# A change to a kernel

A Trainium2 kernel in raw Bass for eight cores. Each change is traced through the code before it is run; then its result is given, and at the end why.

## The inputs

From the reference program:

~~~python
kernel_name = 'mk_macaron_d1_jaxref_1024_81f2fd'
~~~

The reference program's inputs, by name, type and shape, before any split over the cores:

~~~text
L0_attn_hidden_states: float32 [8, 2048, 1024]
L0_attn_Wq: float32 [1024, 1024]
L0_attn_Wk: float32 [1024, 1024]
L0_attn_Wv: float32 [1024, 1024]
L0_attn_Wg1: float32 [128, 1024]
L0_attn_Wg2: float32 [1024, 128]
L0_attn_g_norm_weight: float32 [1024]
L0_attn_Wo: float32 [1024, 1024]
L0_ffn_q_w: float32 [1024, 1024]
L0_ffn_k_w: float32 [1024, 1024]
L0_ffn_v_w: float32 [64, 1024, 128]
L0_ffn_o_w: float32 [64, 128, 1024]
L0_ffn_sel_v_w: float32 [64, 1024]
L0_ffn_sel_o_w: float32 [64, 1024]
L0_ffn_route_scale: float32 [1]
~~~

## The kernel

This version passes the check below. Parts that the changes do not touch are left out, as marked.

~~~python
import contextlib
import numpy as np
import concourse.bass as bass
import concourse.mybir as mybir
from concourse.bass_utils import run_bass_kernel_spmd
F32 = mybir.dt.float32
BF16 = mybir.dt.bfloat16
AF = mybir.ActivationFunctionType
ALU = mybir.AluOpType
AX = mybir.AxisListType
T = 2048
D = 1024
H = 8
E = 8
NT = 16
ND = 8
NCH = 16
EPS_LN = 1e-5
EPS_GLA = 1e-5
SCALE_FFN = float(1.0 / np.sqrt(128.0))
SCALE_GLA = float(128.0 ** -0.5)
NEG_BIG = -1.0e30
class Signal:
    def __init__(self, handle, step):
        self.handle = handle
        self.step = step
        self.n = 0
    def on(self, instruction):
        instruction.then_inc(self.handle, self.step)
        self.n += 1
        return self.n
class Engine:
    def __init__(self, engine):
        self.e = engine
        self.past = {}
    def wait_ge(self, signal, count):
        if count > self.past.get(id(signal), 0):
            self.past[id(signal)] = count
            self.e.wait_ge(signal.handle, count * signal.step)
    def wait_bank(self, freed, bank):
        if bank in freed:
            self.wait_ge(*freed[bank])
COMPUTE_SIGNALS = (
    "cast",
    "ln_var", "ln_veps", "ln_lg", "ln_rstd", "ln_half", "ln_nmr", "ln_xst", "ln_tp", "ln_xn",
    "sel_ps", "sel_ev", "sig", "g_m1", "g_eq1", "g_mk", "g_m2", "g_f", "g_ge", "g_gp",
    "vgate", "ogate",
# ... lines 48 to 55 left out
DMA_SIGNALS = ("ident_in", "const_in", "stg0", "stg1", "gsc0", "gsc1", "gbc", "y_out")
class Pieces:
    def __init__(self):
        self.all = []
        self.groups = {}
    def add(self, name, pieces):
        first = len(self.all)
        for source, dest in pieces:
            self.all.append((source, dest))
        self.groups[name] = (first, len(self.all))
    def last(self, name):
        return self.groups[name][1]
def head_slices(din_t, dst, dst0, h):
    out = []
    for g in range(2):
        v = din_t.ap().rearrange("p (c j) -> p c j", c=ND)
        out.append((v[:, g * 4:(g + 1) * 4, h * 128:(h + 1) * 128],
                    dst[:, dst0 + g * 512:dst0 + (g + 1) * 512].rearrange("p (c j) -> p c j", c=4)))
    return out
def columns(din_t, col0, ncols, dst, dst0):
    return [(din_t.ap()[:, col0 + i * 512:col0 + (i + 1) * 512],
             dst[:, dst0 + i * 512:dst0 + (i + 1) * 512]) for i in range(ncols // 512)]
NSL = H * 4
SPLIT = NSL - 4
def prologue_groups(g):
    return [("sel", g), ("k", 0, g), ("q", 0, g)]
def lead_groups():
    return [("v", 0, i, eg) for i in range(2) for eg in range(2)]
# ... lines 84 to 123 left out
def final_groups():
    for j in range(5, 8):
        yield ("o", NSL - 2, j)
    yield ("den", NSL - 1)
    yield ("ctx", NSL - 1)
    for j in range(8):
        yield ("o", NSL - 1, j)
def bank_numbers():
    banks = {}
    for group in ([g for k in range(4) for g in prologue_groups(k)] + lead_groups()
                  + [g for n in range(NSL) for _, g in slot_groups(n)]
                  + list(final_groups())):
        if group[0] not in ("ctx", "gate"):
            banks[group] = len(banks) % 4
    return banks
NU = 16
def build_program():
    nc = bass.Bass("TRN2", target_bir_lowering=False)
    din = {}
    def inp(name, shape, dtype=F32):
        din[name] = nc.dram_tensor(name, list(shape), dtype, kind="ExternalInput")
# ... lines 145 to 153 left out
    gsc = nc.dram_tensor("gsc", [2 * 4 * 64, 512], BF16)
    y = nc.dram_tensor("y", [128, NT * D], F32, kind="ExternalOutput")
    stk = contextlib.ExitStack()
    def sb(name, part, free, dt):
        return stk.enter_context(nc.sbuf_tensor(name, [part, free], dt))
    def psr(name, part, free, dt):
        return stk.enter_context(nc.psum_tensor(name, [part, free], dt))
    with stk:
        X = sb("X", 128, NT * D, F32)
        XN = sb("XN", 128, ND * T, BF16)
        ARN = sb("ARN", 128, 16384, BF16)
        WA = sb("WA", 128, 8192, BF16)
        WB = sb("WB", 128, 8192, BF16)
        QKW = sb("QKW", 128, 2048, BF16)
        STG = sb("STG", 128, 1024, F32)
        QH = sb("QH", 128, T, BF16)
        KH = sb("KH", 128, T, BF16)
        VH = sb("VH", 128, T, BF16)
        U1 = sb("U1", 128, T, F32)
        EXPT = sb("EXPT", 128, 1024, BF16)
        CTXH = sb("CTXH", 128, 1024, BF16)
        GTM = sb("GTM", 128, NT * 64, F32)
        GOTM = sb("GOTM", 128, NT * 64, BF16)
        GFMH = sb("GFMH", 128, 1024, BF16)
        SCR = sb("SCR", 128, 512, F32)
        SC2 = sb("SC2", 128, 512, F32)
        LNS = sb("LNS", 128, 64, F32)
        IDT = sb("IDT", 128, 128, BF16)
        TRIU = sb("TRIU", 128, 128, BF16)
        ONESB = sb("ONESB", 128, 128, BF16)
        ONESF = sb("ONESF", 128, 128, F32)
        VACC = sb("VACC", 128, 256, F32)
        CTXN = sb("CTXN", 128, 512, BF16)
        ROUTE = sb("ROUTE", 128, 1, F32)
        GNW = sb("GNW", 128, ND, F32)
        PSP = psr("psp", 128, 2048, F32)
        PSB = [PSP[:, i * 512:(i + 1) * 512] for i in range(4)] + [
            psr("psb4", 128, 512, F32)[:, :], psr("psb5", 128, 512, F32)[:, :]]
        PBB = [psr(f"pbb{i}", 128, 1024, BF16) for i in range(2)]
# ... lines 193 to 195 left out
        S.x_in = [Signal(stk.enter_context(nc.semaphore(f"x_in{i}")), 16) for i in range(NT)]
        (S.cast, S.ln_var, S.ln_veps, S.ln_lg, S.ln_rstd, S.ln_half, S.ln_nmr, S.ln_xst, S.ln_tp,
# ... lines 198 to 206 left out
         S.wo_ps, S.wo_add) = (
            Signal(stk.enter_context(nc.semaphore(n)), 1) for n in COMPUTE_SIGNALS)
        S.ident_in, S.const_in, S.stg0, S.stg1, S.gsc0, S.gsc1, S.gbc, S.y_out = (
            Signal(stk.enter_context(nc.semaphore(n)), 16) for n in DMA_SIGNALS)
        S.stg = (S.stg0, S.stg1)
        S.gsc = (S.gsc0, S.gsc1)
        def gla_weights(idx):
            hp, kind = idx // 3, idx % 3
            slot = (idx % 4) * 2048
            if kind < 2:
                src = din[("wk_t", "wq_t")[kind]]
                return (head_slices(src, WA, slot, 2 * hp) + head_slices(src, WA, slot + 1024, 2 * hp + 1))
            src = din["wv_t"].ap().rearrange("p (c j) -> p c j", c=ND)
            return [(src[:, 2 * g:2 * g + 2, hp * 256:(hp + 1) * 256],
                     WA[:, slot + g * 512:slot + (g + 1) * 512].rearrange("p (c j) -> p c j", c=2))
                    for g in range(4)]
        def big_buffer(f, item):
            return (WA[:, :], WB[:, :], ARN[:, 8192:16384])[(item + f) % 3]
        def value_weights(f, h):
            return big_buffer(f, 2 * h - 2 if h else -1)
        def output_weights(f, h):
            return ARN[:, 8192:16384] if (f, h) == (0, 7) else big_buffer(f, 2 * h + 1)
        def value_pieces(f, h):
            return [p for dc in range(ND)
                    for p in columns(din["fv"], dc * H * D + h * 1024, 1024, value_weights(f, h), dc * 1024)]
        def output_pieces(f, h):
            return columns(din["fo"], h * 8192, 8192, output_weights(f, h), 0)
        def head_pieces(h):
            return head_slices(din["fq_t"], QKW, 0, h) + head_slices(din["fk_t"], QKW, 1024, h)
        def slot_loads(f, n):
# ... lines 237 to 248 left out
            elif q4 < 3:
                if h + 2 < H:
                    out.append((("fv0", "fv1")[q4 - 1], f, h + 2))
                elif f == 0 and h + 1 == H:
                    out += [("gw", 2 * q4 - 2), ("gw", 2 * q4 - 1)]
            elif h + 1 < H:
# ... lines 255 to 258 left out
        FSEL = GFMH
# ... lines 260 to 272 left out
            contents["gw", idx] = gla_weights(idx)
        early = ((("fsel", 0), ("qk", 0, 0), ("fv0", 0, 0), ("fv1", 0, 0)),
                 (("fv0", 1, 0), ("fv1", 1, 0), ("qk", 1, 0), ("fsel", 1)))
        P = Pieces()
        for f in range(2):
            for name in early[f]:
                P.add(name, contents[name])
            for n in range(NSL):
                for name in slot_loads(f, n):
                    P.add(name, contents[name])
            if f == 0:
                P.add("wo1", contents["wo1"])
                for idx in range(4, 12):
                    P.add(("gw", idx), contents["gw", idx])
        BANK = bank_numbers()
        def FH(f, h):
            return f * H + h
        def FHQ(f, h, q4):
            return (f * H + h) * 4 + q4
        def GW(hp, kind):
            return ((hp * 3 + kind) % 4) * 2048
        def QS(u, z):
            return QH[:, (u % 2) * 1024 + z * 512:(u % 2) * 1024 + (z + 1) * 512]
        def EK(u, z):
            return (EXPT, CTXH)[u % 2][:, z * 512:(z + 1) * 512]
        def VS(u, i):
            return VH[:, (u % 2) * 1024 + i * 256:(u % 2) * 1024 + (i + 1) * 256]
        def KF(z):
            return U1[:, z * 512:(z + 1) * 512]
        def ZF(z):
            return U1[:, 1024 + z * 512:1024 + (z + 1) * 512]
        def CARRY(z):
            return LNS[:, z:z + 1]
        GNWS = LNS[:, 8:16]
        SSQ = LNS[:, 16:32]
        INV = LNS[:, 32:48]
        GB = (SCR, SC2)
        GTB = GTM[:, :].bitcast(BF16)
        def PTM(z):
            return GTB[:, z * 512:(z + 1) * 512]
        KTT = GTB[:, 1024:2048]
        def SQ(z):
            return GOTM[:, z * 512:(z + 1) * 512]
        def SPB(c):
            return GFMH[:, (c % 2) * 256:(c % 2 + 1) * 256]
        BA = PSB[0:2]
        BSC = PSB[2:4]
        BO = PSB[4:6]
        BKT = PBB[0]
        BST = PBB[1][:, :].bitcast(F32)
        def ES(r):
            return (EXPT[:, 0:512], EXPT[:, 512:1024], CTXH[:, 0:512], CTXH[:, 512:1024])[r % 4]
        UB = U1[:, :].bitcast(BF16)
        LNT = (VH[:, 0:1024], VH[:, 1024:2048], EXPT, CTXH)
        GSCR = ARN[:, 0:4096].bitcast(F32)
        GCTX = ARN[:, 0:4096]
        GBC = ARN[:, 4096:8192]
        RDEN = GOTM[:, :].bitcast(F32)
        DEN = (SCR, SC2)
        BS = PSB[4:6]
        BCTX = (PBB[0][:, :].bitcast(F32), PBB[1][:, :].bitcast(F32))
        def KHB(h):
            return KH[:, :] if h % 2 == 0 else UB[:, 2048:4096]
        def VHB(h):
            return VH[:, :] if h % 2 == 0 else UB[:, 0:2048]
        def QK0(f, wi, g):
            return f * 8 + 2 * g + 1 - wi
        def QKN(f, h, wi, g):
            return (f * (H - 1) + h - 1) * 8 + (1 - wi) * 4 + g
        def SL(f, n):
            return f * NSL + n
        def UZ(u, z):
            return u * 2 + z
        def den_count(f, n, t2):
            done = f * (SPLIT * 15 + (NSL - SPLIT) * 7)
            if n < SPLIT:
                return done + n * 15 + t2
            return done + SPLIT * 15 + (n - SPLIT) * 7 + t2 // 2
        def odd_count(f, n, t2):
            return (f * (NSL - SPLIT) + n - SPLIT) * 8 + (t2 - 1) // 2
        def ODD(n):
            return KH[:, (n % 2) * 1024:(n % 2 + 1) * 1024].bitcast(F32)
        def wait_summed(engine, f, n, t2):
            if n < 0:
                engine.wait_ge(S.den, den_count(f - 1, NSL, 0))
            elif n < SPLIT or t2 % 2 == 0:
                engine.wait_ge(S.den, den_count(f, n, max(1 + n // SPLIT, t2)))
            else:
                engine.wait_ge(S.odd, odd_count(f, n, max(3, t2)))
        def sp_program(e):
            sp = Engine(e)
            def load_x(i):
                S.x_in[i].on(sp.e.dma_start(X[:, i * D:(i + 1) * D], din["x"].ap()[:, i * D:(i + 1) * D]))
# ... lines 366 to 373 left out
        def pool_program(e):
            gp = Engine(e)
            def cast_piece(p):
                gp.wait_ge(S.stg[p % 2], p // 2 + 1)
                S.cast.on(gp.e.tensor_copy(P.all[p][1], STG[:, (p % 2) * 512:(p % 2 + 1) * 512]))
            def cast(name):
                for p in range(*P.groups[name]):
                    cast_piece(p)
            def wait_free(name):
                kind = name[0] if isinstance(name, tuple) else name
                if kind == "fv0":
# ... lines 385 to 389 left out
                    else:
                        gp.wait_ge(S.o_ps, FHQ(name[1], h - 1, 3) * 8 + 8)
                elif kind == "fo0" and name[2] == 0:
                    gp.wait_ge(S.wo_ps, 32 * name[1])
                elif kind == "fo0":
# ... lines 395 to 418 left out
            for f in range(2):
                if f == 1:
                    gp.wait_ge(S.vp_ps, NU * 2)
                    cast(("fv0", 1, 0))
                    cast(("fv1", 1, 0))
                    gp.wait_ge(S.gp_ps, NU * 2)
                    cast(("qk", 1, 0))
                    gp.wait_ge(S.oc_ps, NU * 2)
                    gp.wait_ge(S.spb, NU * 4)
                    cast(("fsel", 1))
                else:
# ... lines 430 to 449 left out
        def pe_program(e):
            pe = Engine(e)
            freed = {}
            def mm(out, lhsT, rhs, start, stop):
                return pe.e.matmul(out, lhsT, rhs, start=start, stop=stop, skip_group_check=True)
            def norm_tile(ln, i):
                pe.wait_ge(S.ident_in, 1)
                pe.wait_ge(S.ln_xst, ln * NT + i + 1)
                pe.wait_bank(freed, ("t", i % 2))
                for dc in range(ND):
                    last = pe.e.transpose(PBB[i % 2][:, dc * 128:(dc + 1) * 128],
                                          LNT[i % 4][:, dc * 128:(dc + 1) * 128],
                                          IDT[:, :])
                S.ln_tp.on(last)
                freed[("t", i % 2)] = (S.ln_xn, ln * NT + i + 1)
            def select_gates(f, g):
                b = BANK["sel", g]
# ... lines 467 to 518 left out
            def output_group(f, n, j):
                b = BANK["o", n, j]
                tl, dh = j // 2, j % 2
                w = output_weights(f, n // 4)
                pe.wait_ge(S.gctx, SL(f, n) * 4 + tl + 1)
                pe.wait_ge(S.cast, P.last(("fo1", f, n // 4)))
                pe.wait_bank(freed, b)
                for x in range(E):
                    last = mm(PSB[b], GCTX[:, x * 512 + tl * 128:x * 512 + (tl + 1) * 128],
                              w[:, x * 1024 + dh * 512:x * 1024 + (dh + 1) * 512], x == 0, x == E - 1)
                S.o_ps.on(last)
                freed[b] = (S.o_ev, SL(f, n) * 8 + j + 1)
            def group(f, g):
                if g[0] == "sel":
                    select_gates(f, g[1])
                elif g[0] in ("q", "k"):
                    head_group(f, "qk".index(g[0]), g[1], g[2])
                elif g[0] == "v":
                    expert_group(f, g[1], g[2], g[3])
                elif g[0] == "gt":
                    gate_transposes(f, g[1])
                elif g[0] == "den":
                    denominators(f, g[1])
                elif g[0] == "o":
                    output_group(f, g[1], g[2])
            def scores(f, r):
                n, t2 = r // NT, r % NT
                h, q4 = n // 4, n % 4
                if h == 0:
                    pe.wait_ge(S.qk0_ev, QK0(f, 1, t2 // 4) + 1)
                    pe.wait_ge(S.qk0_ev, QK0(f, 0, q4) + 1)
                else:
                    pe.wait_ge(S.qk_ev, QKN(f, h, 1, t2 // 4) + 1)
                    pe.wait_ge(S.qk_ev, QKN(f, h, 0, q4) + 1)
                pe.wait_bank(freed, 4 + r % 2)
                S.s_ps.on(mm(BS[r % 2], KHB(h)[:, t2 * 128:(t2 + 1) * 128],
                             QH[:, q4 * 512:(q4 + 1) * 512], True, True))
                freed[4 + r % 2] = (S.es, f * NSL * NT + r + 1)
            def context(f, r):
                n, t2 = r // NT, r % NT
                h = n // 4
                pe.wait_ge(S.es, f * NSL * NT + r + 1)
                pe.wait_ge(S.vh, FH(f, h) * NT + t2 + 1)
                if t2 == 0:
                    pe.wait_bank(freed, ("t", n % 2))
                last = mm(BCTX[n % 2], VHB(h)[:, t2 * 128:(t2 + 1) * 128], ES(r), t2 == 0, t2 == NT - 1)
                if t2 == NT - 1:
                    S.ctx_ps.on(last)
                    freed[("t", n % 2)] = (S.cs, SL(f, n) + 1)
            def ffn(f):
                for i in range(NT):
                    norm_tile(2 * f, i)
                    if i >= 4 and i % 4 < 3:
                        group(f, prologue_groups(i // 4 - 1)[i % 4])
                for g in prologue_groups(3) + lead_groups():
                    group(f, g)
                scores(f, 0)
                scores(f, 1)
                for n in range(NSL):
                    placed = slot_groups(n)
                    for t2 in range(NT):
                        r = n * NT + t2
                        if r + 2 < NSL * NT:
                            scores(f, r + 2)
                        for at, g in placed:
                            if at == t2:
                                group(f, g)
                        context(f, r)
                for g in final_groups():
                    group(f, g)
            def key_group(u, z):
                hp, q4 = u // 4, u % 4
                pe.wait_ge(S.cast, P.last(("gw", hp * 3)))
                pe.wait_bank(freed, z)
                w0 = GW(hp, 0) + z * 1024
                for dc in range(ND):
                    last = mm(BA[z], WA[:, w0 + dc * 128:w0 + (dc + 1) * 128],
                              XN[:, dc * T + q4 * 512:dc * T + (q4 + 1) * 512], dc == 0, dc == ND - 1)
                S.kp_ps.on(last)
                freed[z] = (S.ke, UZ(u, z) + 1)
            def query_group(u, z):
                hp, q4 = u // 4, u % 4
                pe.wait_ge(S.cast, P.last(("gw", hp * 3 + 1)))
                pe.wait_bank(freed, z)
                w0 = GW(hp, 1) + z * 1024
                for dc in range(ND):
                    last = mm(BA[z], WA[:, w0 + dc * 128:w0 + (dc + 1) * 128],
                              XN[:, dc * T + q4 * 512:dc * T + (q4 + 1) * 512], dc == 0, dc == ND - 1)
                S.qp_ps.on(last)
                freed[z] = (S.pq_ev, UZ(u, z) + 1)
            def value_group(u, g):
                hp, q4 = u // 4, u % 4
                pe.wait_ge(S.cast, P.last(("gw", hp * 3 + 2)))
                pe.wait_bank(freed, 2 + g)
                w0 = GW(hp, 2)
                for tl in range(2):
                    t0 = q4 * 512 + (2 * g + tl) * 128
                    for dc in range(ND):
                        last = mm(BSC[g][:, tl * 256:(tl + 1) * 256], XN[:, dc * T + t0:dc * T + t0 + 128],
                                  WA[:, w0 + dc * 256:w0 + (dc + 1) * 256], dc == 0, dc == ND - 1)
                S.vp_ps.on(last)
                freed[2 + g] = (S.vev, UZ(u, g) + 1)
            def gate_group(u, z):
                hp, q4 = u // 4, u % 4
                h = 2 * hp + z
                pe.wait_ge(S.cast, P.last("wg2"))
                pe.wait_ge(S.g1_ev, q4 + 1)
                pe.wait_bank(freed, z)
                S.gp_ps.on(mm(BA[z], QKW[:, 1024 + h * 128:1024 + (h + 1) * 128],
                              G1[:, q4 * 512:(q4 + 1) * 512], True, True))
                freed[z] = (S.gb, UZ(u, z) + 1)
# ... lines 630 to 646 left out
            def chunk(u, j):
                first = u % 4 == 0 and j == 0
                c = slice(j * 128, (j + 1) * 128)
                for z in range(2):
# ... lines 651 to 657 left out
                        pe.wait_ge(S.spb, u * 4 + j)
                        last = mm(BO[z][:, c], SPB(u * 4 + j - 1)[:, zc], QS(u, z)[:, c], False, True)
                    if j == 3:
                        S.oc_ps.on(last)
                        freed[4 + z] = (S.sqb, UZ(u, z) + 1)
                pe.wait_ge(S.ktt, u + 1)
                if first:
                    pe.wait_bank(freed, ("t", 1))
                for z in range(2):
                    zc = slice(z * 128, (z + 1) * 128)
                    last = mm(BST[:, zc], KTT[:, (z * 4 + j) * 128:(z * 4 + j + 1) * 128],
                              VS(u, j)[:, zc], first and z == 0, True)
                S.st_ps.on(last)
                freed[("t", 1)] = (S.spb, u * 4 + j + 1)
            def squares(u):
                pe.wait_bank(freed, 2)
                for j in range(4):
                    for z in range(2):
                        pe.wait_ge(S.sqb, UZ(u, z) + 1)
                        last = mm(BSC[0][:, j:j + 1], SQ(z)[:, j * 128:(j + 1) * 128], ONESB[:, 0:1],
                                  j == 0 and z == 0, True)
                S.sq_ps.on(last)
                freed[2] = (S.ssq, u + 1)
            def output_job(i, dh):
                n = i * 2 + dh
                pe.wait_ge(S.og, UZ(12 + i // 4, 1) + 1)
                pe.wait_ge(S.cast, P.last("wo1"))
                pe.wait_bank(freed, n % 4)
                for hh in range(H):
                    last = mm(PSB[n % 4], ARN[:, hh * T + i * 128:hh * T + (i + 1) * 128],
                              WB[:, hh * 1024 + dh * 512:hh * 1024 + (dh + 1) * 512], hh == 0, hh == H - 1)
                S.wo_ps.on(last)
                freed[n % 4] = (S.wo_add, n + 1)
            def gla():
                pe.wait_ge(S.cast, P.last("wg1"))
                for i in range(6):
                    norm_tile(1, i)
                for g in range(4):
                    for i in range(4 * g + 6, min(4 * g + 10, NT)):
                        norm_tile(1, i)
                    pe.wait_ge(S.ln_xn, NT + 4 * g + 4)
                    pe.wait_bank(freed, g % 2)
                    for dc in range(ND):
                        last = mm(BA[g % 2], QKW[:, dc * 128:(dc + 1) * 128],
                                  XN[:, dc * T + g * 512:dc * T + (g + 1) * 512], dc == 0, dc == ND - 1)
                    S.g1_ps.on(last)
                    freed[g % 2] = (S.g1_ev, g + 1)
                for z in range(2):
                    key_group(0, z)
                for z in range(2):
                    query_group(0, z)
                for g in range(2):
                    value_group(0, g)
                for u in range(NU):
                    more = u + 1 < NU
                    for z in range(2):
                        gate_group(u, z)
                    chunk_scores(u)
                    if more:
                        key_group(u + 1, 0)
                    chunk(u, 0)
                    if more:
                        key_group(u + 1, 1)
                    chunk(u, 1)
                    if u > 0:
                        squares(u - 1)
                    if more:
                        query_group(u + 1, 0)
                    chunk(u, 2)
                    if more:
                        query_group(u + 1, 1)
                    chunk(u, 3)
                    if more:
                        for g in range(2):
                            value_group(u + 1, g)
                for i in range(NT):
                    if i == 4:
                        squares(NU - 1)
                    for dh in range(2):
                        output_job(i, dh)
            ffn(0)
            gla()
            ffn(1)
        def act_program(e):
            act = Engine(e)
            def normalize_tile(ln, i):
                act.wait_ge(S.ln_nmr, ln * 4 + i // 4 + 1)
                act.wait_ge(S.ln_tp, ln * NT + (i - 3 if i > 3 else 0))
                S.ln_xst.on(act.e.activation(LNT[i % 4][:, :], X[:, i * D:(i + 1) * D],
                                             AF.Identity, bias=LNS[:, 32 + i:33 + i],
                                             scale=LNS[:, 48 + i:49 + i]))
            def deviation(ln, g):
                i0 = 4 * g
                rstd = LNS[:, 48 + i0:52 + i0]
                act.wait_ge(S.ln_veps, ln * 4 + g + 1)
                S.ln_lg.on(act.e.activation(rstd, rstd, AF.Ln))
                act.wait_ge(S.ln_lg, ln * 4 + g + 1)
                S.ln_rstd.on(act.e.activation(rstd, rstd, AF.Exp, scale=-0.5))
                act.wait_ge(S.ln_rstd, ln * 4 + g + 1)
            def evict_group(f, g):
                act.wait_ge(S.sel_ps, f * 4 + g + 1)
                S.sel_ev.on(act.e.copy(
                    U1[:, :].rearrange("p (s x) -> p s x", s=2)[:, :, g * 256:(g + 1) * 256].rearrange(
                        "p s (t c) -> p t s c", t=4),
                    PSB[BANK["sel", g]].rearrange("p (t s c) -> p t s c", t=4, s=2)))
                for wi in (1, 0):
                    act.wait_ge(S.qk_ps, f * H * 8 + 2 * g + 2 - wi)
                    S.qk0_ev.on(act.e.copy((QH, KH)[wi][:, g * 512:(g + 1) * 512],
                                           PSB[BANK["qk"[wi], 0, g]]))
            def sigmoid(f, k):
                act.wait_ge(S.sel_ev, f * 4 + 2 * k + 2)
                logits = U1[:, :].rearrange("p (s x) -> p s x", s=2)[:, :, k * 512:(k + 1) * 512]
                S.sig.on(act.e.activation(logits, logits, AF.Sigmoid))
            def reciprocal_denominators(f, n):
                act.wait_ge(S.dn_ps, SL(f, n) + 1)
                act.wait_ge(S.cs, SL(f, n))
                S.lden.on(act.e.activation(RDEN, PSB[BANK["den", n]], AF.Ln))
                act.wait_ge(S.lden, SL(f, n) + 1)
                S.rden.on(act.e.activation(RDEN, RDEN, AF.Exp, scale=-1.0))
            def store_gates(f, g):
                act.wait_ge(S.gt_ev, f * 4 + g + 1)
                row = (f * 4 + g) * 64
                S.gsc[g % 2].on(act.e.dma_start(gsc.ap()[row:row + 64, :],
                                                GFMH[0:64, (g % 2) * 512:(g % 2 + 1) * 512]))
            def spread_gates(f, n):
                h, q4 = n // 4, n % 4
                act.wait_ge(S.gsc[q4 % 2], f * 2 + q4 // 2 + 1)
                act.wait_ge(S.gctx, SL(f, n) * 4)
                row = (f * 4 + q4) * 64 + h * 8
                run = gsc.ap()[row:row + 8, :].rearrange("x t -> (x t)")
                S.gbc.on(act.e.dma_start(GBC, run.partition_broadcast(128)))
            def ffn(f):
                for g in range(4):
                    deviation(2 * f, g)
                    normalize_tile(2 * f, 4 * g)
                    normalize_tile(2 * f, 4 * g + 1)
                    if g > 1:
                        evict_group(f, g - 2)
                    normalize_tile(2 * f, 4 * g + 2)
                    normalize_tile(2 * f, 4 * g + 3)
                sigmoid(f, 0)
                evict_group(f, 2)
                evict_group(f, 3)
                sigmoid(f, 1)
                for n in range(NSL):
                    for t2 in range(NT):
                        r = SL(f, n) * NT + t2
                        act.wait_ge(S.s_ps, r + 1)
                        if t2 >= 4:
                            wait_summed(act, f, n, t2 - 4)
                        else:
                            wait_summed(act, f, n - 1, t2 + 12)
                        S.es.on(act.e.activation(ES(r), BS[r % 2], AF.Exp, scale=SCALE_FFN))
                        if t2 == 4 and n > 0:
                            reciprocal_denominators(f, n - 1)
                        if n == 0 and t2 in (11, 12):
                            store_gates(f, t2 - 11)
                        if n == 1 and t2 in (1, 2):
                            store_gates(f, t2 + 1)
                        if t2 == (8 if n else 13):
                            spread_gates(f, n)
                reciprocal_denominators(f, NSL - 1)
            def front(u):
                for z in range(2):
                    act.wait_ge(S.kp_ps, UZ(u, z) + 1)
                    act.wait_ge(S.kcp, UZ(u - 1, z) + 1)
                    act.wait_ge(S.ksc, UZ(u - 1, z) + 1)
                    S.ke.on(act.e.activation(KF(z), BA[z], AF.Exp))
                for z in range(2):
                    act.wait_ge(S.kcy, UZ(u, z) + 1)
                    S.klz.on(act.e.activation(ZF(z), ZF(z), AF.Ln))
                for z in range(2):
                    act.wait_ge(S.klz, UZ(u, z) + 1)
                    S.kiz.on(act.e.activation(ZF(z), ZF(z), AF.Exp, scale=-1.0))
            def inverse(q4):
                act.wait_ge(S.iv, q4 + 1)
                S.ivl.on(act.e.activation(INV[:, q4 * 4:(q4 + 1) * 4], INV[:, q4 * 4:(q4 + 1) * 4], AF.Ln))
                act.wait_ge(S.ivl, q4 + 1)
                S.inv.on(act.e.activation(INV[:, q4 * 4:(q4 + 1) * 4], INV[:, q4 * 4:(q4 + 1) * 4],
                                          AF.Exp, scale=-0.5))
            def queries(u):
                for z in range(2):
                    act.wait_ge(S.qp_ps, UZ(u, z) + 1)
                    S.pq_ev.on(act.e.activation(QS(u, z), BA[z], AF.Silu))
            def gla():
                for g in range(4):
                    deviation(1, g)
                    for i in range(4 * g, 4 * g + 4):
                        normalize_tile(1, i)
                front(0)
                queries(0)
                for u in range(NU):
                    for z in range(2):
                        act.wait_ge(S.gp_ps, UZ(u, z) + 1)
                        act.wait_ge(S.og, UZ(u - 1, z) + 1)
                        S.gb.on(act.e.activation(GB[z][:, 0:512], BA[z], AF.Silu))
                    if u + 1 < NU:
                        front(u + 1)
                    if u >= 13:
                        inverse(u - 13)
                    if u + 1 < NU:
                        queries(u + 1)
                    for z in range(2):
                        act.wait_ge(S.oc_ps, UZ(u, z) + 1)
                        act.wait_ge(S.og, UZ(u, z) + 1)
                        act.wait_ge(S.sq_ps, u)
                        S.sqb.on(act.e.activation(SQ(z), BO[z], AF.Square, scale=SCALE_GLA))
                inverse(3)
            S.ident_in.on(act.e.dma_start(IDT[:, :], din["ident"].ap()))
            for i in (0, 2, 4, 5, 6, 7, 8, 10, 12, 14):
                S.x_in[i].on(act.e.dma_start(X[:, i * D:(i + 1) * D], din["x"].ap()[:, i * D:(i + 1) * D]))
            for nm, dst in (("triu", TRIU), ("onesb", ONESB), ("onesf", ONESF),
                            ("route", ROUTE), ("gnw", GNW)):
                S.const_in.on(act.e.dma_start(dst[:, :], din[nm].ap()))
            ffn(0)
            gla()
            ffn(1)
            for i in range(NT):
                q4, tl = i // 4, i % 4
                act.wait_ge(S.o_ev, FHQ(1, H - 1, q4) * 8 + tl * 2 + 2)
                S.y_out.on(act.e.dma_start(y.ap()[:, i * D:(i + 1) * D], X[:, i * D:(i + 1) * D]))
            act.wait_ge(S.y_out, NT)
        def dve_program(e):
            dve = Engine(e)
            v = dve.e
            def statistics(ln, i):
                if ln == 0:
                    dve.wait_ge(S.x_in[i], 1)
                elif ln == 1:
                    dve.wait_ge(S.o_ev, FHQ(0, H - 1, i // 4) * 8 + (i % 4) * 2 + 2)
                else:
                    dve.wait_ge(S.wo_add, 2 * i + 2)
                st = SCR[:, (i % 2) * 12:(i % 2) * 12 + 12]
                dve.wait_ge(S.ln_var, ln * NT + i - 1)
                v.bn_stats(st[:, 0:6], X[:, i * D:i * D + 512])
                n = S.ln_half.on(v.bn_stats(st[:, 6:12], X[:, i * D + 512:(i + 1) * D]))
                dve.wait_ge(S.ln_half, n)
                S.ln_var.on(v.bn_aggr(LNS[:, 2 * i:2 * i + 2], st))
            def variance(ln, g):
                i0 = 4 * g
                mv = LNS[:, 2 * i0:2 * i0 + 8].rearrange("p (i k) -> p i k", k=2)
                rstd = LNS[:, 48 + i0:52 + i0].rearrange("p (i k) -> p i k", k=1)
                dve.wait_ge(S.ln_var, ln * NT + i0 + 4)
                S.ln_veps.on(v.tensor_scalar(rstd, mv[:, :, 1:2], EPS_LN, None, ALU.add))
            def shift(ln, g):
                i0 = 4 * g
                mv = LNS[:, 2 * i0:2 * i0 + 8].rearrange("p (i k) -> p i k", k=2)
                nmr = LNS[:, 32 + i0:36 + i0].rearrange("p (i k) -> p i k", k=1)
                rstd = LNS[:, 48 + i0:52 + i0].rearrange("p (i k) -> p i k", k=1)
                dve.wait_ge(S.ln_rstd, ln * 4 + g + 1)
                S.ln_nmr.on(v.scalar_tensor_tensor(nmr, mv[:, :, 0:1], -1.0, rstd, ALU.mult, ALU.mult))
            def place_tile(ln, i):
                dve.wait_ge(S.ln_tp, ln * NT + i + 1)
                dst = XN.ap().rearrange("p (c t) -> p c t", c=ND)[:, :, i * 128:(i + 1) * 128]
                S.ln_xn.on(v.tensor_copy(dst, PBB[i % 2].ap().rearrange("p (c q) -> p c q", c=ND)))
            def layernorm(ln):
                for i in range(4):
                    statistics(ln, i)
                variance(ln, 0)
                shift(ln, 0)
                for g in range(4):
                    for k in range(4):
                        if g < 3:
                            statistics(ln, 4 * g + 4 + k)
                        place_tile(ln, 4 * g + k)
                    if g < 3:
                        variance(ln, g + 1)
                        shift(ln, g + 1)
            def gates(f, half, k):
                done, to = ((S.vgate, GTM), (S.ogate, GOTM))[half]
                dve.wait_ge(S.sig, f * 2 + k + 1)
                if f == 0 and half == 0 and k == 0:
                    dve.wait_ge(S.const_in, 5)
                p, mk, ge = (b[:, :].rearrange("p (g e) -> p g e", e=8) for b in (
                    U1[:, half * 1024 + k * 512:half * 1024 + (k + 1) * 512], GSCR[:, 0:512], GSCR[:, 512:1024]))
                m1, m2, w = (SC2[:, j * 64:(j + 1) * 64] for j in range(3))
                m13, m23, w3 = (m.rearrange("p (g o) -> p g o", o=1) for m in (m1, m2, w))
                dve.wait_ge(S.g_m1, S.g_m1.on(v.reduce_max(m13, p, AX.X)))
                dve.wait_ge(S.g_eq1, S.g_eq1.on(
                    v.tensor_tensor(mk, p, m13.to_broadcast([128, 64, 8]), ALU.is_equal)))
                dve.wait_ge(S.g_mk, S.g_mk.on(
                    v.scalar_tensor_tensor(mk, mk, NEG_BIG, p, ALU.mult, ALU.add)))
                dve.wait_ge(S.g_m2, S.g_m2.on(v.reduce_max(m23, mk, AX.X)))
                dve.wait_ge(S.g_f, S.g_f.on(v.tensor_tensor(w, m1, m2, ALU.add)))
                dve.wait_ge(S.g_ge, S.g_ge.on(
                    v.tensor_tensor(ge, p, m23.to_broadcast([128, 64, 8]), ALU.is_ge)))
                dve.wait_ge(S.g_f, S.g_f.on(v.tensor_scalar(w, w, 1e-9, None, ALU.max)))
                n = S.g_gp.on(v.tensor_tensor(ge, ge, p, ALU.mult))
                dve.wait_ge(S.g_f, S.g_f.on(v.reciprocal(w, w)))
                dve.wait_ge(S.g_f, S.g_f.on(
                    v.tensor_tensor(w, w, ROUTE[:, 0:1].to_broadcast([128, 64]), ALU.mult)))
                dve.wait_ge(S.g_gp, n)
                done.on(v.tensor_tensor(to[:, k * 512:(k + 1) * 512].rearrange("p (g e) -> p g e", e=8), ge,
                                        w3.to_broadcast([128, 64, 8]), ALU.mult))
            def evict_gates(f, g):
                dve.wait_ge(S.gt_ps, f * 4 + g + 1)
                dve.wait_ge(S.gsc[g % 2], f * 2 + g // 2)
                S.gt_ev.on(v.tensor_copy(GFMH[0:64, (g % 2) * 512:(g % 2 + 1) * 512],
                                         PSB[BANK["gt", g]].bitcast(BF16)[0:64, 0:512]))
            def evict_head(f, wi, h, g):
                dve.wait_ge(S.qk_ps, FH(f, h) * 8 + (1 - wi) * 4 + g + 1)
                dst = QH[:, :] if wi == 0 else KHB(h)
                if wi == 0:
                    dve.wait_ge(S.s_ps, (SL(f, (h - 1) * 4 + g) + 1) * NT)
                S.qk_ev.on(v.tensor_copy(dst[:, g * 512:(g + 1) * 512], PSB[BANK["qk"[wi], h, g]]))
            def value_tile(f, h, i):
                n = (FH(f, h) * NT + i) * 8
                vacc = (VACC[:, 0:128], VACC[:, 128:256])
                dve.wait_ge(S.vh, FH(f, h) * NT + i)
                dve.wait_ge(S.vgate, f * 2 + i // 8 + 1)
# ... lines 968 to 980 left out
            def gated_context(f, n):
                m = SL(f, n)
                dve.wait_ge(S.rden, m + 1)
                dve.wait_ge(S.ctx_ps, m + 1)
                dve.wait_ge(S.gctx, m * 4)
                S.cs.on(v.tensor_tensor(CTXN[:, :], BCTX[n % 2], RDEN, ALU.mult))
                dve.wait_ge(S.cs, m + 1)
                dve.wait_ge(S.gbc, m + 1)
                dve.wait_ge(S.o_ps, m * 8)
            def gate_context(tl):
                c = slice(tl * 128, (tl + 1) * 128)
                S.gctx.on(v.tensor_tensor(
                    GCTX.rearrange("p (x t) -> p x t", x=E)[:, :, c],
                    CTXN[:, c].rearrange("p (o t) -> p o t", o=1).to_broadcast([128, E, 128]),
                    GBC.rearrange("p (x t) -> p x t", x=E)[:, :, c], ALU.mult))
            def add_odd(f, n, t2):
                r = SL(f, n) * NT + t2
                dve.wait_ge(S.es, r + 1)
                if t2 == 3:
                    dve.wait_ge(S.dn_ps, SL(f, n) - 1)
                    S.odd.on(v.tensor_tensor(ODD(n), ES(r - 2), ES(r), ALU.add))
                else:
                    dve.wait_ge(S.odd, odd_count(f, n, t2) - 1)
                    S.odd.on(v.tensor_tensor(ODD(n), ODD(n), ES(r), ALU.add))
            def join_sums(f, n):
                dve.wait_ge(S.den, den_count(f, n, 14))
                dve.wait_ge(S.odd, odd_count(f, n, 15))
                S.odd.on(v.tensor_tensor(ODD(n), ODD(n), DEN[n % 2][:, 0:512], ALU.add))
            def out_add(f, n, j):
                ti, dh = (n % 4) * 4 + j // 2, j % 2
                dve.wait_ge(S.o_ps, SL(f, n) * 8 + j + 1)
                x = X[:, ti * D + dh * 512:ti * D + (dh + 1) * 512]
                S.o_ev.on(v.scalar_tensor_tensor(x, PSB[BANK["o", n, j]], 0.5, x, ALU.mult, ALU.add))
            def group(f, g):
                if g[0] == "gate":
                    gates(f, g[1], g[2])
                elif g[0] in ("q", "k"):
                    evict_head(f, "qk".index(g[0]), g[1], g[2])
                elif g[0] == "v" and g[3] == 1:
                    value_tile(f, g[1], g[2])
                elif g[0] == "gt":
                    evict_gates(f, g[1])
                elif g[0] == "ctx":
                    gated_context(f, g[1])
                    if g[1] < SPLIT:
                        for tl in range(4):
                            gate_context(tl)
                elif g[0] == "o":
                    out_add(f, g[1], g[2])
            def ffn(f):
                layernorm(2 * f)
                gates(f, 0, 0)
                for g in lead_groups():
                    group(f, g)
                for n in range(SPLIT):
                    for _, g in slot_groups(n):
                        group(f, g)
                for n in range(SPLIT, NSL):
                    placed = slot_groups(n)
                    for t2 in range(NT):
                        for at, g in placed:
                            if at == t2:
                                group(f, g)
                        if t2 % 2 and t2 > 1:
                            add_odd(f, n, t2)
                        if n > SPLIT and 4 <= t2 < 8:
                            gate_context(t2 - 4)
                    join_sums(f, n)
                for g in final_groups():
                    group(f, g)
                    if g[0] == "ctx":
                        for tl in range(4):
                            gate_context(tl)
# ... lines 1054 to 1059 left out
                                              CARRY(z) if u % 4 else 0.0, ALU.mult, ALU.add))
                S.kcp.on(v.tensor_copy(EK(u, z), KF(z)))
                dve.wait_ge(S.ksc, UZ(u, z) + 1)
                S.kcy.on(v.tensor_copy(CARRY(z), ZF(z)[:, 511:512]))
            def normalize_query(u, z):
                dve.wait_ge(S.kiz, UZ(u, z) + 1)
                dve.wait_ge(S.pq_ev, UZ(u, z) + 1)
                S.qm.on(v.tensor_tensor(QS(u, z), QS(u, z), ZF(z), ALU.mult))
            def evict_values(u, g):
                dve.wait_ge(S.vp_ps, UZ(u, g) + 1)
                S.vev.on(v.tensor_copy(VH[:, (u % 2) * 1024 + g * 512:(u % 2) * 1024 + (g + 1) * 512], BSC[g]))
            def state_copy(u, j):
                dve.wait_ge(S.st_ps, u * 4 + j + 1)
                S.spb.on(v.tensor_copy(SPB(u * 4 + j), BST[:, 0:256]))
            def sum_squares(u):
                hp, q4 = u // 4, u % 4
                ssq = SSQ[:, q4 * 4:(q4 + 1) * 4]
                dve.wait_ge(S.sq_ps, u + 1)
                if hp == 0:
                    S.ssq.on(v.tensor_copy(ssq, BSC[0][:, 0:4]))
                else:
                    dve.wait_ge(S.ssq, u - 3)
                    S.ssq.on(v.tensor_tensor(ssq, ssq, BSC[0][:, 0:4], ALU.add))
                if hp == 3:
                    dve.wait_ge(S.ssq, u + 1)
                    S.iv.on(v.tensor_scalar(INV[:, q4 * 4:(q4 + 1) * 4], ssq, 1.0 / D, EPS_GLA,
                                            ALU.mult, ALU.add))
            def output_add(i, dh):
                n = i * 2 + dh
                dve.wait_ge(S.wo_ps, n + 1)
                dve.wait_ge(S.inv, i // 4 + 1)
                x = X[:, i * D + dh * 512:i * D + (dh + 1) * 512]
                S.wo_add.on(v.scalar_tensor_tensor(x, PSB[n % 4], INV[:, i:i + 1], x, ALU.mult, ALU.add))
            def gla():
                layernorm(1)
                dve.wait_ge(S.ln_xn, 2 * NT)
                S.gnws.on(v.tensor_scalar(GNWS, GNW[:, :], SCALE_GLA, None, ALU.mult))
                for g in range(4):
                    dve.wait_ge(S.g1_ps, g + 1)
                    S.g1_ev.on(v.tensor_copy(G1[:, g * 512:(g + 1) * 512], BA[g % 2]))
                for z in range(2):
                    scan(0, z)
                for z in range(2):
                    normalize_query(0, z)
                for g in range(2):
                    evict_values(0, g)
                for u in range(NU):
                    more = u + 1 < NU
                    dve.wait_ge(S.kt_ps, u + 1)
                    S.ktt.on(v.tensor_copy(KTT, BKT[:, :]))
                    for z in range(2):
                        dve.wait_ge(S.sc_ps, UZ(u, z) + 1)
                        S.ptm.on(v.tensor_tensor(
                            PTM(z).rearrange("p (j t) -> p j t", j=4),
                            BSC[z].rearrange("p (j t) -> p j t", j=4),
                            TRIU[:, :].rearrange("p (o t) -> p o t", o=1).to_broadcast([128, 4, 128]), ALU.mult))
                    state_copy(u, 0)
                    if more:
                        scan(u + 1, 0)
                    state_copy(u, 1)
                    if more:
                        scan(u + 1, 1)
                    if u > 0:
                        sum_squares(u - 1)
                    state_copy(u, 2)
                    state_copy(u, 3)
                    for z in range(2):
                        h = (u // 4) * 2 + z
                        o = ARN[:, h * T + (u % 4) * 512:h * T + (u % 4 + 1) * 512]
                        dve.wait_ge(S.oc_ps, UZ(u, z) + 1)
                        dve.wait_ge(S.gb, UZ(u, z) + 1)
                        dve.wait_ge(S.gnws, 1)
                        S.og.on(v.scalar_tensor_tensor(o, BO[z], GNWS[:, h:h + 1], GB[z][:, 0:512],
                                                       ALU.mult, ALU.mult))
                    if more:
                        evict_values(u + 1, 0)
                        for z in range(2):
                            normalize_query(u + 1, z)
                        evict_values(u + 1, 1)
                for i in range(NT):
                    if i == 4:
                        sum_squares(NU - 1)
                    for dh in range(2):
                        output_add(i, dh)
            ffn(0)
            gla()
            ffn(1)
        with nc.Block() as blk:
            @blk.tensor
            def _(t):
                pe_program(t)
            @blk.vector
            def _(v):
                dve_program(v)
            @blk.scalar
            def _(s):
                act_program(s)
            @blk.gpsimd
            def _(g):
                pool_program(g)
            @blk.sync
            def _(s):
                sp_program(s)
    return nc
def _prep_host(inputs):
    import ml_dtypes
    f = np.ascontiguousarray
    x = np.asarray(inputs["L0_attn_hidden_states"], dtype=np.float32)
    def fm_w(wt):
        w = np.asarray(wt, dtype=np.float32).T
        din_, dout = w.shape
        return f(w.reshape(din_ // 128, 128, dout).transpose(1, 0, 2).reshape(128, -1))
    shared = {
        "wq_t": fm_w(inputs["L0_attn_Wq"]),
        "wk_t": fm_w(inputs["L0_attn_Wk"]),
        "wv_t": fm_w(inputs["L0_attn_Wv"]),
        "wg1_t": fm_w(inputs["L0_attn_Wg1"]),
# ... lines 1177 to 1204 left out
def kernel(**inputs):
    in_maps = _prep_host(inputs)
    nc = build_program()
    res = run_bass_kernel_spmd(nc, in_maps, core_ids=list(range(8)))
    outs = []
    for r in res.results:
        yb = np.asarray(r["y"])
        outs.append(yb.reshape(128, NT, D).transpose(1, 0, 2).reshape(T, D))
    return np.stack(outs, axis=0)
~~~

## The check

Each version is built for the chip and then run in the instruction-level simulator with its race detector on. The run must end, and the outputs must be finite and agree with the reference within bounds. A version can fail by a data race, a semaphore race, a deadlock, NaN or inf, wrong values, a read of memory that it has not written, or a refusal by the build. The simulator fills memory that was never written with NaN and refuses most reads of bytes that still belong to an earlier tile. The race detector takes semaphore waits and drains, with what follows from them, as order. Queue order serves between TensorE's matmuls and transposes, except in the row-tile case below; on another engine it does not order a compute instruction's write after an earlier compute instruction's read, whatever the distance. It also counts as data races, when nothing orders them, two engines on one PSUM bank and 32-partition quadrant, reads included; two matmuls from different row tiles of one tiling mode into one bank and quadrant; and two Pool instructions in which different Q7 cores both read or both write the same 16 partitions, the cores being counted from each operand's start partition. A wait on an engine's compute instruction covers its earlier compute instructions. Most reads of SBUF or PSUM bytes last written under another tensor's name are refused, padding included.

## Change 1, to the kernel above

~~~diff
--- before.py
+++ after.py
@@ -303,6 +303,10 @@
             return U1[:, 1024 + z * 512:1024 + (z + 1) * 512]
         def CARRY(z):
             return LNS[:, z:z + 1]
+        MV = VACC[:, 0:32]
+        NMR = VACC[:, 32:48]
+        RSTD = VACC[:, 48:64]
+        STATS = (VACC[:, 64:76], VACC[:, 76:88])
         GNWS = LNS[:, 8:16]
         SSQ = LNS[:, 16:32]
         INV = LNS[:, 32:48]
@@ -567,6 +571,8 @@
                     freed[("t", n % 2)] = (S.cs, SL(f, n) + 1)
             def ffn(f):
                 for i in range(NT):
+                    if f == 1 and i < 8:
+                        output_tile(i + 8)
                     norm_tile(2 * f, i)
                     if i >= 4 and i % 4 < 3:
                         group(f, prologue_groups(i // 4 - 1)[i % 4])
@@ -688,6 +694,11 @@
                               WB[:, hh * 1024 + dh * 512:hh * 1024 + (dh + 1) * 512], hh == 0, hh == H - 1)
                 S.wo_ps.on(last)
                 freed[n % 4] = (S.wo_add, n + 1)
+            def output_tile(i):
+                if i == 4:
+                    squares(NU - 1)
+                for dh in range(2):
+                    output_job(i, dh)
             def gla():
                 pe.wait_ge(S.cast, P.last("wg1"))
                 for i in range(6):
@@ -730,11 +741,8 @@
                     if more:
                         for g in range(2):
                             value_group(u + 1, g)
-                for i in range(NT):
-                    if i == 4:
-                        squares(NU - 1)
-                    for dh in range(2):
-                        output_job(i, dh)
+                for i in range(8):
+                    output_tile(i)
             ffn(0)
             gla()
             ffn(1)
@@ -744,11 +752,10 @@
                 act.wait_ge(S.ln_nmr, ln * 4 + i // 4 + 1)
                 act.wait_ge(S.ln_tp, ln * NT + (i - 3 if i > 3 else 0))
                 S.ln_xst.on(act.e.activation(LNT[i % 4][:, :], X[:, i * D:(i + 1) * D],
-                                             AF.Identity, bias=LNS[:, 32 + i:33 + i],
-                                             scale=LNS[:, 48 + i:49 + i]))
+                                             AF.Identity, bias=NMR[:, i:i + 1],
+                                             scale=RSTD[:, i:i + 1]))
             def deviation(ln, g):
-                i0 = 4 * g
-                rstd = LNS[:, 48 + i0:52 + i0]
+                rstd = RSTD[:, 4 * g:4 * g + 4]
                 act.wait_ge(S.ln_veps, ln * 4 + g + 1)
                 S.ln_lg.on(act.e.activation(rstd, rstd, AF.Ln))
                 act.wait_ge(S.ln_lg, ln * 4 + g + 1)
@@ -791,10 +798,12 @@
                     deviation(2 * f, g)
                     normalize_tile(2 * f, 4 * g)
                     normalize_tile(2 * f, 4 * g + 1)
-                    if g > 1:
+                    if g == 3 or (f, g) == (0, 2):
                         evict_group(f, g - 2)
                     normalize_tile(2 * f, 4 * g + 2)
                     normalize_tile(2 * f, 4 * g + 3)
+                    if (f, g) == (1, 1):
+                        evict_group(f, 0)
                 sigmoid(f, 0)
                 evict_group(f, 2)
                 evict_group(f, 3)
@@ -887,23 +896,21 @@
                     dve.wait_ge(S.o_ev, FHQ(0, H - 1, i // 4) * 8 + (i % 4) * 2 + 2)
                 else:
                     dve.wait_ge(S.wo_add, 2 * i + 2)
-                st = SCR[:, (i % 2) * 12:(i % 2) * 12 + 12]
+                st = STATS[i % 2]
                 dve.wait_ge(S.ln_var, ln * NT + i - 1)
                 v.bn_stats(st[:, 0:6], X[:, i * D:i * D + 512])
                 n = S.ln_half.on(v.bn_stats(st[:, 6:12], X[:, i * D + 512:(i + 1) * D]))
                 dve.wait_ge(S.ln_half, n)
-                S.ln_var.on(v.bn_aggr(LNS[:, 2 * i:2 * i + 2], st))
+                S.ln_var.on(v.bn_aggr(MV[:, 2 * i:2 * i + 2], st))
             def variance(ln, g):
-                i0 = 4 * g
-                mv = LNS[:, 2 * i0:2 * i0 + 8].rearrange("p (i k) -> p i k", k=2)
-                rstd = LNS[:, 48 + i0:52 + i0].rearrange("p (i k) -> p i k", k=1)
-                dve.wait_ge(S.ln_var, ln * NT + i0 + 4)
+                mv = MV[:, 8 * g:8 * g + 8].rearrange("p (i k) -> p i k", k=2)
+                rstd = RSTD[:, 4 * g:4 * g + 4].rearrange("p (i k) -> p i k", k=1)
+                dve.wait_ge(S.ln_var, ln * NT + 4 * g + 4)
                 S.ln_veps.on(v.tensor_scalar(rstd, mv[:, :, 1:2], EPS_LN, None, ALU.add))
             def shift(ln, g):
-                i0 = 4 * g
-                mv = LNS[:, 2 * i0:2 * i0 + 8].rearrange("p (i k) -> p i k", k=2)
-                nmr = LNS[:, 32 + i0:36 + i0].rearrange("p (i k) -> p i k", k=1)
-                rstd = LNS[:, 48 + i0:52 + i0].rearrange("p (i k) -> p i k", k=1)
+                mv = MV[:, 8 * g:8 * g + 8].rearrange("p (i k) -> p i k", k=2)
+                nmr = NMR[:, 4 * g:4 * g + 4].rearrange("p (i k) -> p i k", k=1)
+                rstd = RSTD[:, 4 * g:4 * g + 4].rearrange("p (i k) -> p i k", k=1)
                 dve.wait_ge(S.ln_rstd, ln * 4 + g + 1)
                 S.ln_nmr.on(v.scalar_tensor_tensor(nmr, mv[:, :, 0:1], -1.0, rstd, ALU.mult, ALU.mult))
             def place_tile(ln, i):
@@ -912,11 +919,15 @@
                 S.ln_xn.on(v.tensor_copy(dst, PBB[i % 2].ap().rearrange("p (c q) -> p c q", c=ND)))
             def layernorm(ln):
                 for i in range(4):
+                    if ln == 2:
+                        add_tile(i + 4)
                     statistics(ln, i)
                 variance(ln, 0)
                 shift(ln, 0)
                 for g in range(4):
                     for k in range(4):
+                        if ln == 2 and g < 2:
+                            add_tile(4 * g + 8 + k)
                         if g < 3:
                             statistics(ln, 4 * g + 4 + k)
                         place_tile(ln, 4 * g + k)
@@ -1090,6 +1101,11 @@
                 dve.wait_ge(S.inv, i // 4 + 1)
                 x = X[:, i * D + dh * 512:i * D + (dh + 1) * 512]
                 S.wo_add.on(v.scalar_tensor_tensor(x, PSB[n % 4], INV[:, i:i + 1], x, ALU.mult, ALU.add))
+            def add_tile(i):
+                if i == 4:
+                    sum_squares(NU - 1)
+                for dh in range(2):
+                    output_add(i, dh)
             def gla():
                 layernorm(1)
                 dve.wait_ge(S.ln_xn, 2 * NT)
@@ -1136,11 +1152,8 @@
                         for z in range(2):
                             normalize_query(u + 1, z)
                         evict_values(u + 1, 1)
-                for i in range(NT):
-                    if i == 4:
-                        sum_squares(NU - 1)
-                    for dh in range(2):
-                        output_add(i, dh)
+                for i in range(4):
+                    add_tile(i)
             ffn(0)
             gla()
             ffn(1)
~~~

### Trace

1. The hunks in order.
   - New views `MV`, `NMR`, `RSTD`, `STATS` on VACC columns 0:88.
   - PE `ffn`: `output_tile(i + 8)` before `norm_tile` for f=1, i<8. This touches banks 0-3, ARN, WB and `wo_ps`.
   - PE `output_tile` added; `gla` now ends with tiles 0..7.
   - ACT: bias, scale and deviation read `NMR`/`RSTD`.
   - ACT `ffn`: for f=1, `evict_group(1, 0)` moves to the end of g=1.
   - DVE statistics, variance and shift move from SCR/LNS to VACC.
   - DVE `layernorm(2)`: `add_tile(i + 4)`, then `add_tile(4 * g + 8 + k)`; `gla` keeps tiles 0..3.

2. Widths. MV is 32 columns, so tile 15 writes 30:32. NMR is 32:48 and RSTD 48:64. The STATS pair is 64:76 and 76:88, and each half-tile `bn_stats` writes 6 columns. Everything fits in VACC's 256 F32 columns. All operands are SBUF F32 starting at partition 0, as the LNS ones were. Nothing grows.

3. Does VACC clash with `value_tile`, which uses `VACC[:, 0:128]`? (Its body is partly left out.)
   - Entering ln=1, `statistics(1,0)` waits `S.o_ev` for a DVE `out_add` of head 7. That wait covers all earlier DVE instructions, value tiles included.
   - Leaving ln=0 or 2, `place_tile(ln,15)` waits `ln_tp` for tile 15. PE's transpose had waited `ln_xst`, so ACT's last reads of NMR and RSTD are over before `lead_groups` writes VACC.
   - DVE's own reads in `shift` are covered by the `S.g_m1` self-wait in `gates`.
   No open pair remains.

4. Are the moved statistics written before they are read? `bn_aggr` waits `ln_half`, `variance` waits `ln_var` of 4g+4, ACT waits `ln_veps`, then `ln_lg`, and `shift` waits `ln_rstd`. STATS reuse two tiles later is held by `ln_var >= ln*NT+i-1`. Each name is written within the same layernorm before use.

5. What does LNS lose? CARRY, GNWS, SSQ and INV stay there. At u%4=0 the scan's initial value is 0.0; hp=0 copies into SSQ, and INV is written under `S.iv`. None needs an old statistic. INV must now survive into layernorm(2), because `output_add` reads `INV[:, i:i+1]` for tiles 4..15. The old NMR at LNS 32:48 would have overwritten it; the new one lies in VACC. Likewise, statistics no longer touch SCR.

6. DVE add order against statistics. gla adds tiles 0..3. With ln=2, i=0 adds tile 4, then takes statistics of tile 0 (`wo_add >= 2`). i=3 adds tile 7, then statistics of 3 (`wo_add >= 8`). g=0 adds 8..11 beside statistics 4..7, and g=1 adds 12..15 beside 8..11. g=2 takes statistics 12..15 with `wo_add` up to 32. Every tile is added once, before its statistics. X ranges for ACT's `normalize_tile` are ordered through `ln_nmr`.

7. The INV chain. ACT's `inverse(3)` ends its gla by waiting `iv` 4, which comes from `sum_squares(15)` at DVE `add_tile(4)`. That needs `sq_ps` 16 from PE `output_tile(4)`, still inside PE's gla. `squares(15)` waits bank 2, last freed by n=6 as `wo_add` 7, which is DVE's tile 3. Tile 4 needs only `inv` 2, issued at u=14. ACT's stop is therefore released before `deviation(2,0)` is required.

8. PE first trips in ffn(1). i=0: tile 8 is n=16,17 on banks 0,1, waiting `wo_add` 13 and 14, which are DVE tile 6. `norm_tile(2,0)` needs `ln_xst` 33. DVE has run `shift(2,0)` after add 7, and next waits `wo_ps` for tile 8, which PE has issued. `place_tile(0)` then waits `ln_tp` 33. Both sides follow the same order: output, then norm.

9. Is there a cycle at i=4..7, where banks 0-3 are shared with `prologue_groups(0)`? `bank_numbers` gives sel 0, k 1, q 2.
   - i=4: n=24,25 use banks 0,1; sel then waits `wo_add` 25.
   - i=5: n=26,27 use banks 2,3; k on bank 1 waits `wo_add` 26.
   - i=6: n=28 needs bank 0 after ACT's sel eviction and n=29 needs bank 1 after the k eviction. Their exact freed entries lie in left-out helpers.
   ACT runs `evict_group(1, 0)` after normalizing 4..7. Those need `ln_nmr` 10, from `shift(2,1)` before add 12, and at most `ln_tp` 36, from norm_tile 3. ACT therefore reaches it without tile 14, and evicts sel, then k.

10. ACT then waits for q, `qk_ps` index 2 of this FFN. PE at i=6, freed by sel and k, issues tile 14, norm 6 and q on bank 2, which needs `wo_add` 27 from tile 13. Norm 6 needs `place_tile(4)`, which DVE does before add 13. i=7: n=30 waits q's eviction and n=31 waits `wo_add` 28. The circle does not close. Had eviction stayed at g=2, it would have stood behind `shift(2,2)`, which comes after tile 15; its relocation avoids that.

11. Later trips. i=8: sel 1 takes bank 3, after n=31 and `wo_add` 32, added at g=1, k=3. `evict_group(1,1)` remains at g=3, after normalizing 13. PE at i=13 has `ln_xst` 13 already, and k of group 2 on bank 3 gets the sel eviction afterwards. For f=0 the condition still gives evictions at g=2 and g=3.

12. Buffers read by the late output jobs, ARN and WB. `gates` writes GSCR in ARN only after `place_tile(2,15)`, which waits on a PE transpose behind all jobs. `("fo0", 1, 0)` maps to `ARN[:, 8192:16384]`, and Pool waits `S.wo_ps` 32 for it. Early `fv` goes to WA (index (-1+1)%3=0), `qk` to QKW, `fsel` to GFMH; output jobs read none. `fv` of head 1 goes to WB; its wait in `wait_free` is left out, as is the load order, so it stays undecided but on printed evidence untouched. The early casts wait `vp_ps`, `gp_ps`, `oc_ps` and `spb`, all met in gla, so no cast waits on a job that needs it.

13. Reused SBUF and PSUM. ACT writes LNT (VH, EXPT, CTXH) after `ln_nmr` 9, which follows `wo_ps` of tile 7, behind every PE chunk. The earlier eviction writes U1, QH and KH after `sel_ps`, likewise behind gla. `norm_tile`'s transposes use PBB under `("t", ...)` waits, apart from banks 0-3. The Trainium skill's PSUM page requires a guard by bank and quadrant; each output bank passes PE to DVE by `wo_ps` and back by `wo_add`. Each output job's `first_mm` clear happens only after the previous group in that bank was read.

14. Weighing: no fault was met in the printed lines. The riskiest access is output job n=28 on bank 0, between sel and its eviction; `pe.wait_bank(freed, n % 4)`, with ACT's `if (f, g) == (1, 1)` placement, closes it for both race and deadlock. The left-out WB release is the residual doubt. The forecast is a pass.

Verdict before the run: it passes the check (chance of passing: 85 in 100).

### Result

The version passed the check. It also gave the right result on a Trainium2 chip.

## Why change 1 passed

A near version deadlocked:

~~~text
DeadlockException: Deadlock detected!
simulate(): machine quiescent with 5 timeline(s) still parked — deadlock:
  Core 0: DVE waits for PE, PE waits for ACT, ACT waits for DVE.
  Core 0: DVE is stuck at I-22344 (EventSemaphore, just before kernel.py:1101): wo_ps (Sem189) is 28 and must be >= 29. PE I-10223 (Matmult, kernel.py:458) would add 1, but comes 8 instructions after I-10215, where PE is stuck; 3 more instructions would add to it.
[cut]
~~~

From that version to this one:

~~~diff
--- before.py
+++ after.py
@@ -799,8 +799,10 @@
                     normalize_tile(2 * f, 4 * g)
                     normalize_tile(2 * f, 4 * g + 1)
-                    if g > 1:
+                    if g == 3 or (f, g) == (0, 2):
                         evict_group(f, g - 2)
                     normalize_tile(2 * f, 4 * g + 2)
                     normalize_tile(2 * f, 4 * g + 3)
+                    if (f, g) == (1, 1):
+                        evict_group(f, 0)
                 sigmoid(f, 0)
                 evict_group(f, 2)
~~~

The weakest place is bank 0 in the second FFN. PE writes `sel` 0 there at i=4, and output job n=28 (tile 14) at i=6 waits for ACT to evict it.

The near version evicted group 0 at g=2, behind `deviation(2, 2)`. That call waits `ln_veps` 11, and DVE issues that increment in `variance(2, 2)`, after adds 12..15. So DVE waited for tile 14, PE for the eviction and ACT for DVE.

The message agrees: `wo_ps` is 28 (jobs 0..27) and must reach 29. PE stands 8 instructions before the increment, which fits one wait and the 8 matmuls of n=28. Three more increments remain, n=29..31. The message gives the engine cycle; ACT's exact instruction is not in the printed part; by the code it is the `ln_veps` wait, the first one ahead of the eviction that these counts leave unmet.

`if (f, g) == (1, 1):` moves the eviction behind `normalize_tile` 4..7, which need `ln_nmr` 10 (issued before add 12) and `ln_tp` 36. ACT then drains `sel` and k, PE issues tile 14 and q, and the circle opens. `g == 3 or (f, g) == (0, 2)` prevents a second eviction.

The deciding rule comes from the code: each engine waits in its own program order, so an eviction must not stand behind a result that needs the evicted bank. The version also ran correctly on the chip.

The trace in hindsight. Steps 9 and 10 decided it. They follow n=28, the moved eviction and q, and name the g=2 placement that deadlocks the near version.

Step 11 is false at "has `ln_xst` 13 already": tile 13 needs count 2*16+13+1 = 46. Its order still holds. Step 14 is false at "between sel and its eviction": n=28 waits for the eviction and comes after it.

Steps 3, 9 and 12 rested partly on left-out lines: the body of `value_tile`, the freed entries of the select and head groups, and the release of WB. The pass settles for this program that none of these breaks the check.

To carry over. When work on shared PSUM banks is interleaved with a later phase, follow each bank's evicting engine in program order. Check that nothing ahead of the eviction needs a result that waits for that bank's next use.
